# A change to a kernel

A Trainium2 kernel in raw Bass. Each change is traced through the code before it is run; then its result is given, and at the end why.

## The inputs

From the reference program:

~~~python
kernel_name = 'mk_flamingo_gated_d2_seqx_r4_67c017'
~~~

The reference program's inputs, by name, type and shape:

~~~text
x: float32 [4, 512, 512]
ctx_512: float32 [4, 512, 128]
g_xattn: float32 [2]
g_ffn: float32 [2]
L0_xattn_Wq: float32 [2048, 512]
L0_xattn_w_kc_q: float32 [16, 128, 384]
L0_xattn_w_kc_kv: float32 [16, 128, 128]
L0_xattn_W_qr: float32 [16, 384, 64]
L0_xattn_W_kr: float32 [16, 128, 64]
L0_xattn_Wo: float32 [512, 2048]
L0_ffn_lut: float32 [16]
L0_ffn_gate_idx: int32 [1376, 512]
L0_ffn_up_idx: int32 [1376, 512]
L0_ffn_down_idx: int32 [512, 1376]
L1_xattn_Wq: float32 [128, 128]
L1_xattn_Wk: float32 [128, 128]
L1_xattn_gamma_raw: float32 []
L1_ffn_gate_w: float32 [64, 512]
L1_ffn_w_gate: float32 [64, 512, 256]
L1_ffn_w_up: float32 [64, 512, 256]
L1_ffn_w_down: float32 [64, 256, 512]
~~~

## The kernel

This version passes the check below. Parts that the changes do not touch are left out, as marked.

~~~python
from contextlib import ExitStack
import numpy as np
import concourse.bass as bass
from concourse import mybir
ALU = mybir.AluOpType
ACT = mybir.ActivationFunctionType
F32 = mybir.dt.float32
F32R = mybir.dt.float32r
BF16 = mybir.dt.bfloat16
I32 = mybir.dt.int32
U32 = mybir.dt.uint32
AX = mybir.AxisListType.X
P = 128
BATCH, SEQ, DIM = 4, 512, 512
T = BATCH * SEQ
TILES = T // P
KT = DIM // P
SEQ_T = SEQ // P
# ... lines 19 to 22 left out
FT = (INTER + P - 1) // P
# ... lines 24 to 32 left out
EXPERTS, CHOSEN, CAP, FE = 64, 8, 256, 256
FET = FE // P
HALVES = CAP // P
# ... lines 36 to 38 left out
def need(eng, sem, n):
    if isinstance(n, int) and n <= 0:
        return
    eng.wait_ge(sem, n)
def stand(eng):
    eng.nop(nofuse=True)
class Chain:
    def __init__(self, eng, sem, base=0):
        self.eng, self.sem, self.base, self.n = eng, sem, base, 0
    def add(self, ins):
        ins.then_inc(self.sem, 1)
        self.n += 1
        return self.n
    def now(self):
        self.eng.wait_ge(self.sem, self.base + self.n)
    def link(self, ins):
        self.add(ins)
        self.now()
def scoped(nc, stack):
    def sb(name, shape, dt=F32):
        return stack.enter_context(nc.sbuf_tensor(name, shape, dt))
    def banks(name, n):
        return [stack.enter_context(nc.psum_tensor(f"{name}{i}", [P, 512], F32)) for i in range(n)]
    def sem(name):
        return stack.enter_context(nc.semaphore(name))
    return sb, banks, sem
def split_product(pe, out, a_parts, b_parts, start, stop, before_low=None):
    (a_hi, a_lo), (b_hi, b_lo) = a_parts, b_parts
    pe.matmul(out, a_hi, b_hi, start=start, stop=False)
    pe.matmul(out, a_lo, b_hi, start=False, stop=False)
    if before_low is not None:
        before_low()
    return pe.matmul(out, a_hi, b_lo, start=False, stop=stop)
# ... lines 72 to 81 left out
def phase_prepare(nc, a, x_sb, xT, kvT, kv, ident, g):
    with ExitStack() as stack:
        sb, banks, sem = scoped(nc, stack)
        GROUP = HEADS // BATCH
# ... lines 86 to 95 left out
        stats = sb("stats1", [P, TILES, 6])
        mv = sb("mv1", [P, TILES, 2])
        ve = sb("ve1", [P, TILES])
        half = sb("half1", [P, SEQ_T])
        rstd = sb("rstd1", [P, TILES])
        xn = sb("xn1", [P, 4, DIM])
        ps = banks("prep", 8)
# ... lines 103 to 134 left out
        block = stack.enter_context(nc.Block())
# ... lines 136 to 165 left out
        def _(pool):
            pool.memset(half[:, :], -0.5).then_inc(s_half, 1)
            pool.wait_ge(s_half, 1)
            for b in range(BATCH):
                pool.wait_ge(s_var, b + 1)
                lo = b * SEQ_T
                pool.tensor_tensor(rstd[:, lo:lo + SEQ_T], ve[:, lo:lo + SEQ_T], half[:, :], ALU.pow)\
                    .then_inc(s_rstd, 1)
# ... lines 174 to 245 left out
        def _(dve):
# ... lines 247 to 261 left out
            for b in range(BATCH):
# ... lines 263 to 265 left out
                ins = dve.tensor_tensor(tmp[:, r, H:], tok[:, r, 0:H], stab[:, :, H:], ALU.mult)
# ... lines 267 to 287 left out
            ch.add(dve.tensor_tensor(g["mix"][:, 0:1], g["tmp"][:, 1:2], g["th"][:, 1:2], ALU.mult))
            ch.link(dve.tensor_tensor(g["tmp"][:, 2:3], g["tmp"][:, 0:1], g["th"][:, 1:2], ALU.mult))
            ch.add(dve.tensor_scalar(g["mix"][:, 1:2], g["tmp"][:, 2:3], 0.25, None, ALU.mult))
def phase_attention(nc, a, x_sb, xT, kvT, kv, ident, g):
    with ExitStack() as stack:
        sb, banks, sem = scoped(nc, stack)
# ... lines 294 to 307 left out
        nmax = sb("nmax", [P, 2, SEQ_T])
# ... lines 309 to 313 left out
        kept = sb("kept", [P, SEQ])
        top8 = sb("top8", [P, 8])
# ... lines 316 to 331 left out
        block = stack.enter_context(nc.Block())
        TOPK_OPS = 2 * ROUNDS + 2
# ... lines 334 to 337 left out
        def loop(eng, body):
            body(0)
            with eng.Fori(1, HEADS - 1) as i:
                body(i)
            body(HEADS - 1)
# ... lines 343 to 366 left out
            def body(h):
                weights(h)
# ... lines 369 to 422 left out
            def exps(u, b, js):
                for j in js:
                    act.wait_ge(s["max_done"], u * 4 + j + 1)
                    if j == 0:
                        need(act, s["t_full"], u * 4 - 4)
                    act.activation(attn[:, b % 2, j, :], ps_s[j % 2][:, :], ACT.Exp, bias=nmax[:, b % 2, j:j + 1],
                                   accum_out=esum[:, b % 2, j:j + 1]).then_inc(s["exp_done"], 1)
# ... lines 430 to 594 left out
        def _(dve):
            def rope_ab(u, r):
                dve.wait_ge(s["ab_full"], u * 2 + r + 1)
                need(dve, s["ab_add"], u * 2)
                for t, tab in (((0, 0), (3, QT + 1)), ((1, QT), (2, 1)))[r]:
                    ins = dve.tensor_tensor(prod[:, t, :], ps_r[r][:, :], rot[:, tab, :], ALU.mult)
                ins.then_inc(s["a_mul" if r == 0 else "b_mul"], 1)
            def rope_c(u):
                need(dve, s["c_add"], u)
                for t in range(2):
                    dve.wait_ge(s["cc_full"], u * 2 + t + 1)
                    ins = dve.tensor_tensor(prod[:, 4 + t, :], ps_r[t][:, :], rot[:, 2 + QT * t, :], ALU.mult)
# ... lines 607 to 623 left out
            def topk(h, n):
                base = h * TOPK_OPS
# ... lines 626 to 670 left out
            def body(h):
                for b in range(BATCH):
                    u = h * 4 + b
                    first = isinstance(h, int) and u == 0
                    last = isinstance(h, int) and u == UNITS - 1
# ... lines 676 to 692 left out
                        add_out(u - 1, (b - 1) % 4, (0, 1, 2))
                    if not last:
                        rope_c(u + 1)
                    if not first:
                        add_out(u - 1, (b - 1) % 4, (3,))
# ... lines 698 to 704 stand in the diff
        xT = sb("xT2", [P, 2, KT, SEQ], F32R)
# ... lines 706 to 712 stand in the diff
        stats = sb("stats2", [P, SEQ_T, 6])
        mv = sb("mv2", [P, SEQ_T, 2])
# ... lines 715 to 728 stand in the diff
            body(0)
            with eng.Fori(1, BATCH - 1) as b:
                body(b)
            body(BATCH - 1)
        def last(b):
            return isinstance(b, int) and b == BATCH - 1
        @block.sync
        def _(sp):
# ... lines 737 to 748 stand in the diff
            def gate_up(b, f):
                n = b * FT + f
# ... lines 751 to 761 stand in the diff
                n = b * FT + f
                pe.wait_ge(s["h_lo"], n + 1)
                pe.wait_ge(s["d_lo"], n + 1)
                if f == 0:
                    need(pe, s["o_add"], b * SEQ_T)
                for j in range(SEQ_T):
                    q = slice(j * P, (j + 1) * P)
# ... lines 769 to 786 stand in the diff
                n = b * FT + f
                i = [f in tiles for tiles in w_group].index(True)
                act.wait_ge(s_w[i], 16 * len(w_group[i]))
                need(act, s["u_full"], n if f == 0 else n - 1)
                act.activation(gu[:, f % 2, 0, :], lw[:, f, 0:GU_W], ACT.Copy).then_inc(s["gu_hi"], 1)
            def high_d(b, f):
                n = b * FT + f
                need(act, s["down"], n if f == 0 else n - 1)
                act.activation(dn[:, f % 2, 0, :], lw[:, f, GU_W:], ACT.Copy).then_inc(s["d_hi"], 1)
            def evac_x(b):
                for j in range(SEQ_T):
                    act.wait_ge(s["xt_full"], b * SEQ_T + j + 1)
                    act.activation(xT[:, 0, :, j * P:(j + 1) * P],
                                   ps_x[j][:, :].rearrange("p (k c) -> p k c", k=KT), ACT.Copy)\
                        .then_inc(s["xt_evac"], 1)
# ... lines 802 to 827 stand in the diff
                pool.wait_ge(s["var"], b + 1)
                pool.tensor_tensor(rstd[:, :], ve[:, :], half[:, :], ALU.pow).then_inc(s["rstd"], 1)
            def low_parts(b, f):
                n = b * FT + f
                pool.wait_ge(s["gu_hi"], n + 1)
                pool.tensor_tensor(gu[:, f % 2, 1, :], lw[:, f, 0:GU_W], gu[:, f % 2, 0, :], ALU.subtract)\
                    .then_inc(s["gu_lo"], 1)
# ... lines 835 to 853 stand in the diff
                return x_sb[:, bass.ds(b * SEQ_T + j, 1), :].rearrange("p o d -> p (o d)")
            def variance(b):
                ch = Chain(dve, s["ch"], b * STATS)
                norm_stats(dve, ch, [x_tile(b, j) for j in range(SEQ_T)], stats, mv, ve).then_inc(s["var"], 1)
# ... lines 858 to 863 stand in the diff
            def low_x(b):
                for j in range(SEQ_T):
                    dve.wait_ge(s["xt_evac"], b * SEQ_T + j + 1)
                    part = slice(j * P, (j + 1) * P)
                    dve.tensor_tensor(xT[:, 1, :, part], ps_x[j][:, :].rearrange("p (k c) -> p k c", k=KT),
                                      xT[:, 0, :, part], ALU.subtract).then_inc(s["x_lo"], 1)
# ... lines 870 to 1059 stand in the diff
                        ch.add(dve.max(top8[:, j, :], logit[:, j, :]))
                    ch.now()
                    dve.tensor_scalar(nmax[:, :], top8[:, :, 0], -1.0, None, ALU.mult).then_inc(s["nmax"], 1)
                    for j in range(SEQ_T):
                        ch.add(dve.match_replace(rest[:, j, :], top8[:, j, :], logit[:, j, :], LOWEST))
# ... lines 1065 to 1081 stand in the diff
                        ch.add(dve.scalar_tensor_tensor(w[:, j, :], prob[:, j, :], rden[:, j:j + 1], valid[:, j, :],
# ... lines 1083 to 1093 stand in the diff
        GROUP = 4
        raw = {w: sb("raw_" + w, [P, 2, KT * FE]) for w in "gud"}
        cut = {w: sb("cut_" + w, [P, 2, 2, KT * FE], F32R) for w in "gud"}
        slots = sb("slots", [P, CAP])
        slotsb = sb("slotsb", [P, CAP], BF16)
# ... lines 1099 to 1111 left out
        th = sb("th_e", [P, FET * CAP])
        u = sb("u_e", [P, FET * CAP])
        hT = sb("hT_e", [P, FET * CAP])
        hcut = sb("hcut", [P, 2, FET * CAP], F32R)
        y = sb("y_e", [P, 2, HALVES, DIM])
        ps_tab, ps_g, ps_u = banks("ps_tgu", 3)
        ps_x = banks("ps_xg", 2)
# ... lines 1119 to 1121 left out
        s = {n: sem("e_" + n) for n in """const slots cur_made pick_made tab_full tab_read ch tabled xt_full xt_evac
            gu_full tanh_done u_made h_made y_full y_evac scat out g_hi g_lo u_hi u_lo d_hi d_lo h_hi h_lo x_lo""".split()}
        block = stack.enter_context(nc.Block())
        def loop(eng, body):
            body(0)
            with eng.Fori(1, EXPERTS // GROUP - 1) as i:
                body(i)
            body(EXPERTS // GROUP - 1)
        def last_group(i):
            return isinstance(i, int) and i > 0
# ... lines 1132 to 1134 left out
        def _(sp):
            def body(i):
                for q in range(GROUP):
                    e, k = i * GROUP + q, q % 2
                    one = bass.ds(e, 1)
                    for w, name, n in (("g", "w_gate", KT), ("u", "w_up", KT), ("d", "w_down", FET)):
                        need(sp, s[w + "_hi"], e - 1)
                        need(sp, s[w + "_lo"], e - 1)
                        sp.dma_start(raw[w][:, k, :].rearrange("p (k f) -> p k f", k=n),
                                     a[name][one, :, :].rearrange("o (k p) f -> p (o k) f", p=P)).then_inc(s_w[k], 16)
# ... lines 1145 to 1149 left out
        def _(pool):
# ... lines 1151 to 1189 left out
            def body(i):
                for q in range(GROUP):
                    if not (isinstance(i, int) and i == 0 and q == 0):
                        scatter(i, q, 1)
                    if not (last_group(i) and q == GROUP - 1):
                        low_part("g", i, q, 1)
                        low_part("u", i, q, 1)
                    if not (last_group(i) and q >= GROUP - 2):
                        gather(i, q, 2)
# ... lines 1199 to 1201 left out
        def _(pe):
            def tabulate(i, q, ahead):
# ... lines 1204 to 1206 left out
                for n in range(HALVES):
                    for t in range(TILES):
                        mm = pe.matmul(ps_tab[:, n * 6:(n + 1) * 6], pick[:, k, t, n * P:(n + 1) * P],
# ... lines 1210 to 1254 left out
            def body(i):
                for q in range(GROUP):
                    gate_up(i, q)
                    if not (last_group(i) and q >= GROUP - 2):
                        tabulate(i, q, 2)
                    if not (last_group(i) and q == GROUP - 1):
                        turn(i, q, 1)
                    down(i, q)
            loop(pe, body)
        @block.scalar
        def _(act):
# ... lines 1266 to 1279 left out
            def body(i):
# ... lines 1281 to 1303 left out
        def _(dve):
# ... lines 1305 to 1308 left out
                dve.tensor_copy(cur[:, k, :], r["place"][:, :, one].rearrange("p t o -> p (t o)"))\
                    .then_inc(s["cur_made"], 1)
                dve.tensor_copy(vals[:, k, :, 0:3], r["parts"][:, :, :, one].rearrange("p t c o -> p t (c o)"))\
# ... lines 1312 to 1316 left out
            PER = 5
            def make_table(i, q, ahead):
# ... lines 1319 to 1340 left out
            def low_part_x(i, q, ahead):
                e = i * GROUP + q + ahead
                dve.wait_ge(s["xt_evac"], e * 2 + 2)
                for n in range(HALVES):
                    half = slice(n * P, (n + 1) * P)
                    ins = dve.tensor_tensor(xgT[:, 1, :, half], ps_x[n][:, :].rearrange("p (k c) -> p k c", k=KT),
                                            xgT[:, 0, :, half], ALU.subtract)
                ins.then_inc(s["x_lo"], 1)
            dve.wait_ge(s["const"], 8)
# ... lines 1350 to 1358 left out
            def body(i):
                for q in range(GROUP):
                    e = i * GROUP + q
                    dve.wait_ge(s["tanh_done"], e + 1)
                    dve.scalar_tensor_tensor(u[:, :], th[:, :], 1.0, ps_g[:, :], ALU.add, ALU.mult)\
                        .then_inc(s["u_made"], 1)
                    dve.wait_ge(s["gu_full"], e * 2 + 2)
# ... lines 1366 to 1378 stand in the diff
def build(nc, a, out):
    with ExitStack() as stack:
        def sb(name, shape, dt=F32):
            return stack.enter_context(nc.sbuf_tensor(name, shape, dt))
        ident = sb("ident", [P, P])
        g = {"raw": sb("g_raw", [P, 5]), "th": sb("g_th", [P, 5]), "tmp": sb("g_tmp", [P, 3]),
             "mix": sb("g_mix", [P, 2]), "lut": sb("g_lut", [P, LUT])}
        with nc.semaphore("s_ident") as s_ident, nc.Block() as block:
            @block.gpsimd
            def _(pool):
                pool.memset(ident[:, :], 0.0).then_inc(s_ident, 1)
                pool.wait_ge(s_ident, 1)
                pool.affine_select(out=ident[:, :], in_=ident[:, :], compare_op=ALU.not_equal, fill=1.0, base=0,
                                   pattern=[[-1, P]], channel_multiplier=1).then_inc(s_ident, 1)
        with nc.sbuf_tensor("x_sb", [P, TILES, DIM], F32) as x_sb:
            with nc.sbuf_tensor("xT", [P, KT, T], F32) as xT:
# ... lines 1395 to 1405 stand in the diff
    f = np.arange(length, dtype=np.float32)[:, None] * inv[None, :]
    return np.repeat(np.sin(f), 2, axis=-1), np.repeat(np.cos(f), 2, axis=-1)
def tables():
    half = D_CQ // 2
    sin, cos = rope(SEQ, D_CQ)
    sign = np.where(np.arange(D_CQ) < half, -1.0, 1.0).astype(np.float32)
    cols = latent_columns()
# ... lines 1413 to 1417 left out
def latent_columns():
    half = D_CQ // 2
    a, rest = np.arange(P), np.arange(P, half)
    return [a, a + half, np.concatenate([rest, rest + half]), np.concatenate([rest + half, rest])]
def kernel(**inputs):
# ... lines 1423 to 1425 left out
    cols = latent_columns()
    pad = lambda m: np.concatenate([m, np.full((FT * P - INTER, m.shape[1]), LUT, m.dtype)])
    by_tile = lambda m: pad(m).reshape(FT, P, KT, P).transpose(3, 0, 2, 1).reshape(P, FT, KT * P)
    down = pad(v["L0_ffn_down_idx"].T).reshape(FT, P, DIM).transpose(1, 0, 2)
# ... lines 1430 to 1459 left out
~~~

## The check

Each version is built for the chip and then run in the instruction-level simulator with its race detector on. The run must end, and the outputs must be finite and agree with the reference within bounds. A version can fail by a data race, a semaphore race, a deadlock, NaN or inf, wrong values, a read of memory that it has not written, or a refusal by the build. The simulator fills memory that was never written with NaN and refuses most reads of bytes that still belong to an earlier tile.

## Change 1, to the kernel above

~~~diff
--- before.py
+++ after.py
@@ -698,7 +698,7 @@
             loop(dve, body)
             low_part(ctx, ps_t[1], "ctx", UNITS - 1)
             add_out(UNITS - 1, 3, range(4))
-def phase_swiglu(nc, a, x_sb, ident, g):
+def phase_swiglu_mix(nc, a, x_sb, ident, g, r):
     with ExitStack() as stack:
         sb, banks, sem = scoped(nc, stack)
         lw = sb("lw", [P, FT, F_W])
@@ -706,7 +706,7 @@
         gu = sb("gu", [P, 2, 2, GU_W], F32R)
         dn = sb("dn", [P, 2, 2, DIM], F32R)
         hcut = sb("hcut2", [P, 2, 2, SEQ], F32R)
-        th = sb("th2", [P, 2, SEQ])
+        th = sb("th2", [P, SEQ])
         u = sb("u2", [P, SEQ])
         h = sb("h2", [P, SEQ])
         xn = sb("xn2", [P, SEQ_T, DIM])
@@ -715,14 +715,43 @@
         ve = sb("ve2", [P, SEQ_T])
         half = sb("half2", [P, SEQ_T])
         rstd = sb("rstd2", [P, SEQ_T])
-        ps_g = banks("ps_g", 2)
-        ps_u = banks("ps_u", 2)
+        kept = sb("kept_m", [P, SEQ_T, SEQ])
+        stats3 = sb("stats3", [P, SEQ_T, 6])
+        mv3 = sb("mv3", [P, SEQ_T, 2])
+        ve3 = sb("ve3", [P, SEQ_T])
+        rstd3 = sb("rstd3", [P, SEQ_T])
+        scl = sb("scl", [P, SEQ_T])
+        shift = sb("shift", [P, SEQ_T])
+        xnT = sb("xnT", [P, SEQ_T, DIM])
+        gw = sb("gw", [P, KT, EXPERTS])
+        logit = sb("logit", [P, SEQ_T, EXPERTS])
+        rest = sb("rest", [P, SEQ_T, EXPERTS])
+        top8 = sb("rtop8", [P, SEQ_T, 8])
+        nmax = sb("rnmax", [P, SEQ_T])
+        prob = sb("prob", [P, SEQ_T, EXPERTS])
+        psum_e = sb("psum_e", [P, SEQ_T])
+        rden = sb("rden", [P, SEQ_T])
+        sel = sb("sel", [P, SEQ_T, EXPERTS])
+        selb = sb("selb", [P, SEQ_T, EXPERTS], BF16)
+        valid = sb("valid", [P, SEQ_T, EXPERTS])
+        taken = sb("taken", [P, EXPERTS])
+        takenb = sb("takenb", [P, EXPERTS], BF16)
+        count = sb("count", [P, EXPERTS])
+        posp = sb("posp", [P, SEQ_T, EXPERTS])
+        w = sb("rw", [P, SEQ_T, EXPERTS])
+        before = sb("before", [P, P], BF16)
+        ones = sb("ones", [P, P], BF16)
+        zeros = sb("zeros", [P, DIM])
+        ps_g, ps_u = banks("ps_gu", 2)
         ps_o = banks("ps_o", SEQ_T)
-        ps_x = (ps_g[1], ps_u[1], ps_g[0], ps_u[0])
+        ps_m = banks("ps_m", 2)
+        ps_x = (ps_m[0], ps_m[1], ps_g, ps_u)
         w_group = (range(0, 1), range(1, 2), range(2, 5), range(5, FT))
         s_w = [sem(f"f_w{i}") for i in range(len(w_group))]
         s = {n: sem("f_" + n) for n in """half ch var rstd xn_made xt_full xt_evac x_lo gu_hi gu_lo d_hi d_lo
-            g_full u_full tanh_done u_made h_made h_hi h_lo down o_add""".split()}
+            g_full u_full tanh_done u_made h_made h_hi h_lo down o_add
+            kept_in gw_in const a_full a_used m_var m_rstd m_ch x_new m_xn xn_out acc_out m_xt_full m_xt_evac
+            l_full nmax prob_done selb_made p_full routed""".split()}
         block = stack.enter_context(nc.Block())
         STATS = 2 * SEQ_T
         def loop(eng, body):
@@ -737,12 +766,28 @@
             for i, tiles in enumerate(w_group):
                 for f in tiles:
                     sp.dma_start(lw[:, f, :], a["lutw"][:, f * F_W:(f + 1) * F_W]).then_inc(s_w[i], 16)
+            sp.dma_start(gw[:, :, :], a["gw"]).then_inc(s["gw_in"], 16)
+            sp.wait_ge(s["const"], 4)
+            for k in range(HALVES):
+                sp.dma_start(a["acc"][T + k * P:T + (k + 1) * P, :], zeros[:, :]).then_inc(s["acc_out"], 16)
+            for m in range(BATCH):
+                need(sp, s["x_new"], m * SEQ_T)
+                sp.dma_start(kept[:, :, :], a["kept"][m * SEQ_T:(m + 1) * SEQ_T].rearrange("i p n -> p i n"))\
+                    .then_inc(s["kept_in"], 16)
+                rows = slice(m * SEQ, (m + 1) * SEQ)
+                sp.wait_ge(s["x_new"], (m + 1) * SEQ_T)
+                sp.dma_start(a["acc"][rows].rearrange("(i p) d -> p i d", p=P), x_sb[:, m * SEQ_T:(m + 1) * SEQ_T, :])\
+                    .then_inc(s["acc_out"], 16)
+                sp.wait_ge(s["m_xn"], (m + 1) * SEQ_T)
+                sp.dma_start(a["xn"][rows].rearrange("(i p) d -> p i d", p=P), xn[:, :, :]).then_inc(s["xn_out"], 16)
+            sp.wait_ge(s["acc_out"], 16 * (HALVES + BATCH))
+            sp.wait_ge(s["xn_out"], 16 * BATCH)
         @block.tensor
         def _(pe):
             def turn(b, js):
                 for j in js:
                     pe.wait_ge(s["xn_made"], b * SEQ_T + j + 1)
-                    need(pe, s["h_made"], b * FT - (1 if j < 2 else 0))
+                    need(pe, s["routed"] if j < 2 else s["h_made"], b - 1 if j < 2 else b * FT)
                     for k in range(KT):
                         tr = pe.transpose(ps_x[j][:, k * P:(k + 1) * P], xn[:, j, k * P:(k + 1) * P], ident[:, :])
                     tr.then_inc(s["xt_full"], 1)
@@ -751,11 +796,11 @@
                 if f == 0:
                     pe.wait_ge(s["x_lo"], b * SEQ_T + SEQ_T)
                 pe.wait_ge(s["gu_lo"], n + 1)
-                need(pe, s["h_made"], n if f == 0 else n - 1)
-                for m, (ps, full) in enumerate(((ps_g, "g_full"), (ps_u, "u_full"))):
+                for m, (ps, full, used) in enumerate(((ps_g, "g_full", "u_made"), (ps_u, "u_full", "h_made"))):
+                    need(pe, s[used], n)
                     for k in range(KT):
                         cols = slice((m * KT + k) * P, (m * KT + k + 1) * P)
-                        mm = split_product(pe, ps[f % 2][:, :], (gu[:, f % 2, 0, cols], gu[:, f % 2, 1, cols]),
+                        mm = split_product(pe, ps[:, :], (gu[:, f % 2, 0, cols], gu[:, f % 2, 1, cols]),
                                            (xT[:, 0, k, :], xT[:, 1, k, :]), k == 0, k == KT - 1)
                     mm.then_inc(s[full], 1)
             def down(b, f):
@@ -769,18 +814,72 @@
                     mm = split_product(pe, ps_o[j][:, :], (hcut[:, f % 2, 0, q], hcut[:, f % 2, 1, q]),
                                        (dn[:, f % 2, 0, :], dn[:, f % 2, 1, :]), f == 0, f == FT - 1)
                 mm.then_inc(s["down"], 1)
+            def turn_kept(m, js):
+                pe.wait_ge(s["kept_in"], m * 16 + 16)
+                for j in js:
+                    if j >= 2:
+                        pe.wait_ge(s["a_used"], m * SEQ_T + j - 1)
+                    for k in range(SEQ_T):
+                        tr = pe.transpose(ps_m[j % 2][:, k * P:(k + 1) * P], kept[:, k, j * P:(j + 1) * P], ident[:, :])
+                    tr.then_inc(s["a_full"], 1)
+            def turn_mixed(m, js):
+                for j in js:
+                    pe.wait_ge(s["m_xn"], m * SEQ_T + j + 1)
+                    if j < 2:
+                        pe.wait_ge(s["a_used"], m * SEQ_T + j + 3)
+                    else:
+                        pe.wait_ge(s["m_xt_evac"], m * SEQ_T + j - 1)
+                    for k in range(KT):
+                        tr = pe.transpose(ps_m[j % 2][:, k * P:(k + 1) * P], xn[:, j, k * P:(k + 1) * P], ident[:, :])
+                    tr.then_inc(s["m_xt_full"], 1)
+            def logits(m):
+                pe.wait_ge(s["m_xt_evac"], m * SEQ_T + SEQ_T)
+                for j in range(SEQ_T):
+                    for k in range(KT):
+                        mm = pe.matmul(ps_m[0][:, j * EXPERTS:(j + 1) * EXPERTS], xnT[:, j, k * P:(k + 1) * P],
+                                       gw[:, k, :], start=(k == 0), stop=(k == KT - 1))
+                mm.then_inc(s["l_full"], 1)
+            def places(m):
+                pe.wait_ge(s["selb_made"], m + 1)
+                for j in range(SEQ_T):
+                    out = ps_m[1][:, j * EXPERTS:(j + 1) * EXPERTS]
+                    pe.matmul(out, before[:, :], selb[:, j, :], start=True, stop=False)
+                    for k in range(j):
+                        pe.matmul(out, ones[:, :], selb[:, k, :], start=False, stop=False)
+                    mm = pe.matmul(out, ones[:, :], takenb[:, :], start=False, stop=True)
+                mm.then_inc(s["p_full"], 1)
             turn(0, range(SEQ_T))
+            pe.wait_ge(s["gw_in"], 16)
+            pe.wait_ge(s["const"], 5)
             def body(b):
+                mix = not (isinstance(b, int) and b == 0)
                 for f in range(FT):
                     gate_up(b, f)
+                    if mix and f == 1:
+                        turn_kept(b - 1, (0, 1))
+                    if mix and f == 7:
+                        turn_mixed(b - 1, (0, 1))
+                    if mix and f == 8:
+                        logits(b - 1)
+                    if mix and f == 9:
+                        places(b - 1)
                     if f == FT - 1 and not last(b):
                         turn(b + 1, (0, 1))
                     if f > 0:
                         down(b, f - 1)
+                    if mix and f == 3:
+                        turn_kept(b - 1, (2, 3))
+                    if mix and f == 7:
+                        turn_mixed(b - 1, (2, 3))
                 if not last(b):
                     turn(b + 1, (2, 3))
                 down(b, FT - 1)
             loop(pe, body)
+            m = BATCH - 1
+            turn_kept(m, range(SEQ_T))
+            turn_mixed(m, range(SEQ_T))
+            logits(m)
+            places(m)
         @block.scalar
         def _(act):
             def high_gu(b, f):
@@ -802,26 +901,44 @@
             high_gu(0, 0)
             high_d(0, 0)
             evac_x(0)
+            def evac_mixed(m, js):
+                for j in js:
+                    act.wait_ge(s["m_xt_full"], m * SEQ_T + j + 1)
+                    act.activation(xnT[:, j, :], ps_m[j % 2][:, :], ACT.Copy).then_inc(s["m_xt_evac"], 1)
+            def exps(m):
+                act.wait_ge(s["nmax"], m + 1)
+                for j in range(SEQ_T):
+                    act.activation(prob[:, j, :], logit[:, j, :], ACT.Exp, bias=nmax[:, j:j + 1],
+                                   accum_out=psum_e[:, j:j + 1]).then_inc(s["prob_done"], 1)
             def body(b):
+                mix = not (isinstance(b, int) and b == 0)
                 for f in range(FT):
                     n = b * FT + f
+                    if mix and f == 9:
+                        exps(b - 1)
                     if f < FT - 1:
                         high_gu(b, f + 1)
                     act.wait_ge(s["g_full"], n + 1)
-                    need(act, s["u_made"], n if f == 0 else n - 1)
-                    act.activation(th[:, f % 2, :], ps_g[f % 2][:, :], ACT.Tanh, scale=0.5)\
+                    need(act, s["u_made"], n)
+                    act.activation(th[:, :], ps_g[:, :], ACT.Tanh, scale=0.5)\
                         .then_inc(s["tanh_done"], 1)
                     if f == FT - 1 and not last(b):
                         high_gu(b + 1, 0)
                     act.wait_ge(s["h_made"], n + 1)
                     need(act, s["down"], n if f == 0 else n - 1)
                     act.activation(hcut[:, f % 2, 0, :], h[:, :], ACT.Copy).then_inc(s["h_hi"], 1)
+                    if mix and f == 7:
+                        evac_mixed(b - 1, (0, 1))
                     if f < FT - 1:
                         high_d(b, f + 1)
+                    if mix and f == 7:
+                        evac_mixed(b - 1, (2, 3))
                 if not last(b):
                     evac_x(b + 1)
                     high_d(b + 1, 0)
             loop(act, body)
+            evac_mixed(BATCH - 1, range(SEQ_T))
+            exps(BATCH - 1)
         @block.gpsimd
         def _(pool):
             def inverse_root(b):
@@ -835,19 +952,36 @@
                 pool.wait_ge(s["d_hi"], n + 1)
                 pool.tensor_tensor(dn[:, f % 2, 1, :], lw[:, f, GU_W:], dn[:, f % 2, 0, :], ALU.subtract)\
                     .then_inc(s["d_lo"], 1)
+            def inverse_root_mixed(n):
+                pool.wait_ge(s["m_var"], n + 1)
+                pool.tensor_tensor(rstd3[:, :], ve3[:, :], half[:, :], ALU.pow).then_inc(s["m_rstd"], 1)
             pool.memset(half[:, :], -0.5).then_inc(s["half"], 1)
             pool.wait_ge(s["half"], 1)
             inverse_root(0)
             low_parts(0, 0)
+            pool.memset(zeros[:, :], 0.0).then_inc(s["const"], 1)
+            pool.memset(ones[:, :], 1.0).then_inc(s["const"], 1)
+            pool.memset(takenb[:, :], 0.0).then_inc(s["const"], 1)
+            pool.memset(taken[:, :], 0.0).then_inc(s["const"], 1)
+            pool.wait_ge(s["const"], 4)
+            pool.affine_select(out=before[:, :], in_=ones[:, :], compare_op=ALU.is_gt, fill=0.0, base=0,
+                               pattern=[[1, P]], channel_multiplier=-1).then_inc(s["const"], 1)
             def body(b):
+                mix = not (isinstance(b, int) and b == 0)
                 for f in range(FT):
                     if f < FT - 1:
                         low_parts(b, f + 1)
-                    if f == 3 and not last(b):
+                    if mix and f == 0:
+                        inverse_root_mixed(b * 2 - 2)
+                    if mix and f == 5:
+                        inverse_root_mixed(b * 2 - 1)
+                    if f == 7 and not last(b):
                         inverse_root(b + 1)
                 if not last(b):
                     low_parts(b + 1, 0)
             loop(pool, body)
+            inverse_root_mixed(BATCH * 2 - 2)
+            inverse_root_mixed(BATCH * 2 - 1)
         @block.vector
         def _(dve):
             def x_tile(b, j):
@@ -858,6 +992,8 @@
                 assert ch.n == STATS
             def normed(b):
                 dve.wait_ge(s["rstd"], b + 1)
+                need(dve, s["xn_out"], b * 16 - 16)
+                need(dve, s["m_xt_full"], b * SEQ_T - SEQ_T)
                 for j in range(SEQ_T):
                     dve.tensor_scalar(xn[:, j, :], x_tile(b, j), mv[:, j, 0:1], rstd[:, j:j + 1],
                                       ALU.subtract, ALU.mult).then_inc(s["xn_made"], 1)
@@ -870,190 +1006,63 @@
             variance(0)
             normed(0)
             low_x(0)
-            def body(b):
-                for f in range(FT):
-                    n = b * FT + f
-                    dve.wait_ge(s["tanh_done"], n + 1)
-                    dve.scalar_tensor_tensor(u[:, :], th[:, f % 2, :], 1.0, ps_g[f % 2][:, :], ALU.add, ALU.mult)\
-                        .then_inc(s["u_made"], 1)
-                    dve.wait_ge(s["u_full"], n + 1)
-                    dve.wait_ge(s["u_made"], n + 1)
-                    dve.scalar_tensor_tensor(h[:, :], u[:, :], 0.5, ps_u[f % 2][:, :], ALU.mult, ALU.mult)\
-                        .then_inc(s["h_made"], 1)
-                    dve.wait_ge(s["h_hi"], n + 1)
-                    dve.tensor_tensor(hcut[:, f % 2, 1, :], h[:, :], hcut[:, f % 2, 0, :], ALU.subtract)\
-                        .then_inc(s["h_lo"], 1)
-                    if f == 2 and not last(b):
-                        variance(b + 1)
-                    if f == 5 and not last(b):
-                        normed(b + 1)
-                if not last(b):
-                    low_x(b + 1)
-                dve.wait_ge(s["down"], b * FT + FT)
-                for j in range(SEQ_T):
-                    dve.scalar_tensor_tensor(x_tile(b, j), ps_o[j][:, :], g["th"][:, 2:3], x_tile(b, j),
-                                             ALU.mult, ALU.add).then_inc(s["o_add"], 1)
-            loop(dve, body)
-def phase_mix_route(nc, a, x_sb, ident, g, r):
-    with ExitStack() as stack:
-        sb, banks, sem = scoped(nc, stack)
-        kept = sb("kept_m", [P, 2, SEQ_T, SEQ])
-        stats = sb("stats", [P, SEQ_T, 6])
-        mv = sb("mv", [P, SEQ_T, 2])
-        ve = sb("ve", [P, SEQ_T])
-        half = sb("half", [P, SEQ_T])
-        rstd = sb("rstd", [P, SEQ_T])
-        scl = sb("scl", [P, SEQ_T])
-        shift = sb("shift", [P, SEQ_T])
-        xn = sb("xn", [P, SEQ_T, DIM])
-        xnT = sb("xnT", [P, SEQ_T, DIM])
-        gw = sb("gw", [P, KT, EXPERTS])
-        logit = sb("logit", [P, SEQ_T, EXPERTS])
-        rest = sb("rest", [P, SEQ_T, EXPERTS])
-        top8 = sb("rtop8", [P, SEQ_T, 8])
-        nmax = sb("rnmax", [P, SEQ_T])
-        prob = sb("prob", [P, SEQ_T, EXPERTS])
-        psum_e = sb("psum_e", [P, SEQ_T])
-        rden = sb("rden", [P, SEQ_T])
-        sel = sb("sel", [P, SEQ_T, EXPERTS])
-        selb = sb("selb", [P, SEQ_T, EXPERTS], BF16)
-        valid = sb("valid", [P, SEQ_T, EXPERTS])
-        taken = sb("taken", [P, EXPERTS])
-        takenb = sb("takenb", [P, EXPERTS], BF16)
-        count = sb("count", [P, EXPERTS])
-        posp = sb("posp", [P, SEQ_T, EXPERTS])
-        w = sb("rw", [P, SEQ_T, EXPERTS])
-        before = sb("before", [P, P], BF16)
-        ones = sb("ones", [P, P], BF16)
-        zeros = sb("zeros", [P, DIM])
-        ps_a = banks("ps_a", 2)
-        ps_x = banks("ps_x", 4)
-        ps_l, ps_p = banks("ps_l", 2)
-        s_kept = [sem(f"m_kept{j}") for j in range(2)]
-        s = {n: sem("m_" + n) for n in """gw_in const consts a_full a_used var rstd ch x_new xn_made xn_out acc_out xt_full
-            xt_evac l_full nmax prob_done selb_made p_full stage moe_const zero_out""".split()}
-        block = stack.enter_context(nc.Block())
-        def x_tile(b, j):
-            return x_sb[:, bass.ds(b * SEQ_T + j, 1), :].rearrange("p o d -> p (o d)")
-        @block.sync
-        def _(sp):
-            sp.dma_start(gw[:, :, :], a["gw"]).then_inc(s["gw_in"], 16)
-            with sp.Fori(0, BATCH // 2) as i:
-                for j in range(2):
-                    sp.wait_ge(s["x_new"], i * 2 * SEQ_T)
-                    sp.dma_start(kept[:, j, :, :],
-                                 a["kept"][bass.ds((i * 2 + j) * SEQ_T, SEQ_T), :, :].rearrange("i p n -> p i n"))\
-                        .then_inc(s_kept[j], 16)
-                for j in range(2):
-                    b = i * 2 + j
-                    sp.wait_ge(s["x_new"], b * SEQ_T + SEQ_T)
-                    sp.dma_start(a["acc"][bass.ds(b * SEQ, SEQ), :].rearrange("(i p) d -> p i d", p=P),
-                                 x_sb[:, bass.ds(b * SEQ_T, SEQ_T), :]).then_inc(s["acc_out"], 16)
-                    sp.wait_ge(s["xn_made"], b * SEQ_T + SEQ_T)
-                    sp.dma_start(a["xn"][bass.ds(b * SEQ, SEQ), :].rearrange("(i p) d -> p i d", p=P),
-                                 xn[:, :, :]).then_inc(s["xn_out"], 16)
-            sp.wait_ge(s["consts"], 5)
-            for k in range(HALVES):
-                sp.dma_start(a["acc"][T + k * P:T + (k + 1) * P, :], zeros[:, :]).then_inc(s["zero_out"], 16)
-            sp.wait_ge(s["zero_out"], 16 * HALVES)
-            sp.wait_ge(s["acc_out"], 16 * BATCH)
-            sp.wait_ge(s["xn_out"], 16 * BATCH)
-        @block.gpsimd
-        def _(pool):
-            pool.memset(half[:, :], -0.5).then_inc(s["consts"], 1)
-            pool.memset(zeros[:, :], 0.0).then_inc(s["consts"], 1)
-            pool.memset(ones[:, :], 1.0).then_inc(s["consts"], 1)
-            pool.memset(takenb[:, :], 0.0).then_inc(s["consts"], 1)
-            pool.memset(taken[:, :], 0.0).then_inc(s["consts"], 1)
-            pool.wait_ge(s["consts"], 5)
-            pool.affine_select(out=before[:, :], in_=ones[:, :], compare_op=ALU.is_gt, fill=0.0, base=0,
-                               pattern=[[1, P]], channel_multiplier=-1).then_inc(s["consts"], 1)
-            with pool.Fori(0, BATCH) as b:
-                for n in range(2):
-                    pool.wait_ge(s["var"], b * 2 + n + 1)
-                    pool.tensor_tensor(rstd[:, :], ve[:, :], half[:, :], ALU.pow).then_inc(s["rstd"], 1)
-        @block.tensor
-        def _(pe):
-            pe.wait_ge(s["gw_in"], 16)
-            pe.wait_ge(s["consts"], 6)
-            with pe.Fori(0, BATCH // 2) as i:
-                for slot in range(2):
-                    b = i * 2 + slot
-                    pe.wait_ge(s_kept[slot], i * 16 + 16)
-                    for j in range(SEQ_T):
-                        if j < 2:
-                            pe.wait_ge(s["a_used"], b * SEQ_T)
-                        else:
-                            pe.wait_ge(s["a_used"], b * SEQ_T + j - 1)
-                        for k in range(SEQ_T):
-                            tr = pe.transpose(ps_a[j % 2][:, k * P:(k + 1) * P], kept[:, slot, k, j * P:(j + 1) * P],
-                                              ident[:, :])
-                        tr.then_inc(s["a_full"], 1)
-                    for j in range(SEQ_T):
-                        pe.wait_ge(s["xn_made"], b * SEQ_T + j + 1)
-                        pe.wait_ge(s["xt_evac"], b * SEQ_T)
-                        for k in range(KT):
-                            tr = pe.transpose(ps_x[j][:, k * P:(k + 1) * P], xn[:, j, k * P:(k + 1) * P], ident[:, :])
-                        tr.then_inc(s["xt_full"], 1)
-                    for j in range(SEQ_T):
-                        pe.wait_ge(s["xt_evac"], b * SEQ_T + j + 1)
-                        for k in range(KT):
-                            mm = pe.matmul(ps_l[:, j * EXPERTS:(j + 1) * EXPERTS], xnT[:, j, k * P:(k + 1) * P],
-                                           gw[:, k, :], start=(k == 0), stop=(k == KT - 1))
-                        mm.then_inc(s["l_full"], 1)
-                    pe.wait_ge(s["selb_made"], b + 1)
-                    for j in range(SEQ_T):
-                        out = ps_p[:, j * EXPERTS:(j + 1) * EXPERTS]
-                        pe.matmul(out, before[:, :], selb[:, j, :], start=True, stop=False)
-                        for k in range(j):
-                            pe.matmul(out, ones[:, :], selb[:, k, :], start=False, stop=False)
-                        mm = pe.matmul(out, ones[:, :], takenb[:, :], start=False, stop=True)
-                    mm.then_inc(s["p_full"], 1)
-        @block.scalar
-        def _(act):
-            with act.Fori(0, BATCH) as b:
-                for j in range(SEQ_T):
-                    act.wait_ge(s["xt_full"], b * SEQ_T + j + 1)
-                    act.activation(xnT[:, j, :], ps_x[j][:, :], ACT.Copy).then_inc(s["xt_evac"], 1)
-                for j in range(SEQ_T):
-                    act.wait_ge(s["nmax"], b + 1)
-                    act.activation(prob[:, j, :], logit[:, j, :], ACT.Exp, bias=nmax[:, j:j + 1],
-                                   accum_out=psum_e[:, j:j + 1]).then_inc(s["prob_done"], 1)
-        @block.vector
-        def _(dve):
-            PER = 50
-            with dve.Fori(0, BATCH // 2) as i:
-                for slot in range(2):
-                    b = i * 2 + slot
-                    ch = Chain(dve, s["ch"], b * PER)
-                    tiles = [x_tile(b, j) for j in range(SEQ_T)]
-                    norm_stats(dve, ch, tiles, stats, mv, ve).then_inc(s["var"], 1)
-                    dve.wait_ge(s["rstd"], b * 2 + 1)
-                    ch.link(dve.tensor_scalar(shift[:, :], rstd[:, :], g["mix"][:, 0:1], None, ALU.mult))
+            SCALE, VAR2, SELECT, PLACE, ROUTE_OPS = 8, 15, 23, 34, 49
+            def chain(m, at):
+                return Chain(dve, s["m_ch"], m * ROUTE_OPS + at)
+            def add_columns(m, js):
+                for j in js:
+                    dve.wait_ge(s["a_full"], m * SEQ_T + j + 1)
+                    dve.scalar_tensor_tensor(x_tile(m, j), ps_m[j % 2][:, :], g["mix"][:, 1:2], x_tile(m, j),
+                                             ALU.mult, ALU.add).then_inc(s["a_used"], 1)
+            def add_rows(m, js):
+                for j in js:
+                    dve.wait_ge(s["a_used"], m * SEQ_T + j + 1)
+                    dve.scalar_tensor_tensor(x_tile(m, j), kept[:, j, :], g["mix"][:, 1:2], x_tile(m, j),
+                                             ALU.mult, ALU.add).then_inc(s["x_new"], 1)
+            def mixing(m, step):
+                tiles = [x_tile(m, j) for j in range(SEQ_T)]
+                if step == 0:
+                    dve.wait_ge(s["o_add"], m * SEQ_T + SEQ_T)
+                    stand(dve)
+                    ch = chain(m, 0)
+                    norm_stats(dve, ch, tiles, stats3, mv3, ve3).then_inc(s["m_var"], 1)
+                    assert ch.n == SCALE
+                if step == 1:
+                    ch = chain(m, SCALE)
+                    dve.wait_ge(s["m_rstd"], m * 2 + 1)
+                    ch.link(dve.tensor_scalar(shift[:, :], rstd3[:, :], g["mix"][:, 0:1], None, ALU.mult))
                     ch.link(dve.tensor_scalar(scl[:, :], shift[:, :], 1.0, None, ALU.add))
-                    ch.link(dve.scalar_tensor_tensor(shift[:, :], shift[:, :], -1.0, mv[:, :, 0], ALU.mult, ALU.mult))
+                    ch.link(dve.scalar_tensor_tensor(shift[:, :], shift[:, :], -1.0, mv3[:, :, 0], ALU.mult, ALU.mult))
                     for j in range(SEQ_T):
                         ch.add(dve.tensor_scalar(tiles[j], tiles[j], scl[:, j:j + 1], shift[:, j:j + 1],
                                                  ALU.mult, ALU.add))
                     ch.now()
+                    assert ch.n == VAR2 - SCALE
+                if step == 2:
+                    add_columns(m, (0, 1))
+                if step == 3:
+                    add_rows(m, (0, 1))
+                if step == 4:
+                    add_columns(m, (2, 3))
+                    add_rows(m, (2, 3))
+                if step == 5:
+                    dve.wait_ge(s["x_new"], m * SEQ_T + SEQ_T)
+                    stand(dve)
+                    ch = chain(m, VAR2)
+                    norm_stats(dve, ch, tiles, stats3, mv3, ve3).then_inc(s["m_var"], 1)
+                    assert ch.n == SELECT - VAR2
+                if step == 6:
+                    dve.wait_ge(s["m_rstd"], m * 2 + 2)
+                    if isinstance(m, int):
+                        need(dve, s["xn_out"], m * 16)
                     for j in range(SEQ_T):
-                        dve.wait_ge(s["a_full"], b * SEQ_T + j + 1)
-                        dve.scalar_tensor_tensor(tiles[j], ps_a[j % 2][:, :], g["mix"][:, 1:2], tiles[j],
-                                                 ALU.mult, ALU.add).then_inc(s["a_used"], 1)
-                    for j in range(SEQ_T):
-                        dve.wait_ge(s["a_used"], b * SEQ_T + j + 1)
-                        dve.scalar_tensor_tensor(tiles[j], kept[:, slot, j, :], g["mix"][:, 1:2], tiles[j],
-                                                 ALU.mult, ALU.add).then_inc(s["x_new"], 1)
-                    dve.wait_ge(s["x_new"], b * SEQ_T + SEQ_T)
-                    stand(dve)
-                    norm_stats(dve, ch, tiles, stats, mv, ve).then_inc(s["var"], 1)
-                    dve.wait_ge(s["rstd"], b * 2 + 2)
-                    dve.wait_ge(s["xn_out"], b * 16)
-                    for j in range(SEQ_T):
-                        dve.tensor_scalar(xn[:, j, :], tiles[j], mv[:, j, 0:1], rstd[:, j:j + 1],
-                                          ALU.subtract, ALU.mult).then_inc(s["xn_made"], 1)
-                    dve.wait_ge(s["l_full"], b * SEQ_T + SEQ_T)
-                    ch.link(dve.tensor_copy(logit[:, :, :], ps_l[:, 0:SEQ_T * EXPERTS]
+                        dve.tensor_scalar(xn[:, j, :], tiles[j], mv3[:, j, 0:1], rstd3[:, j:j + 1],
+                                          ALU.subtract, ALU.mult).then_inc(s["m_xn"], 1)
+            def routing(m, step):
+                if step == 8:
+                    ch = chain(m, SELECT)
+                    dve.wait_ge(s["l_full"], m + 1)
+                    ch.link(dve.tensor_copy(logit[:, :, :], ps_m[0][:, 0:SEQ_T * EXPERTS]
                                             .rearrange("p (j e) -> p j e", j=SEQ_T)))
                     stand(dve)
                     for j in range(SEQ_T):
@@ -1065,17 +1074,22 @@
                     ch.now()
                     ch.link(dve.tensor_tensor(sel[:, :, :], rest[:, :, :], logit[:, :, :], ALU.not_equal))
                     dve.tensor_copy(selb[:, :, :], sel[:, :, :]).then_inc(s["selb_made"], 1)
-                    dve.wait_ge(s["p_full"], b + 1)
-                    places = ps_p[:, 0:SEQ_T * EXPERTS].rearrange("p (j e) -> p j e", j=SEQ_T)
+                    ch.link(dve.tensor_reduce(count[:, :], sel[:, :, :].rearrange("p j e -> p e j"), AX, ALU.add))
+                    assert ch.n == PLACE - SELECT
+                if step == 9:
+                    ch = chain(m, PLACE)
+                    dve.wait_ge(s["p_full"], m + 1)
+                    places = ps_m[1][:, 0:SEQ_T * EXPERTS].rearrange("p (j e) -> p j e", j=SEQ_T)
                     ch.link(dve.scalar_tensor_tensor(valid[:, :, :], places, float(CAP), sel[:, :, :],
                                                      ALU.is_lt, ALU.mult))
-                    ch.link(dve.scalar_tensor_tensor(posp[:, :, :], places, 1.0, valid[:, :, :], ALU.add, ALU.mult))
-                    ch.add(dve.tensor_scalar(r["place"][:, bass.ds(b * SEQ_T, SEQ_T), :], posp[:, :, :], -1.0, None,
+                    dve.scalar_tensor_tensor(posp[:, :, :], places, 1.0, valid[:, :, :], ALU.add, ALU.mult)\
+                        .then_inc(s["routed"], 1)
+                    dve.wait_ge(s["routed"], m + 1)
+                    ch.add(dve.tensor_scalar(r["place"][:, bass.ds(m * SEQ_T, SEQ_T), :], posp[:, :, :], -1.0, None,
                                              ALU.add))
-                    ch.link(dve.tensor_reduce(count[:, :], sel[:, :, :].rearrange("p j e -> p e j"), AX, ALU.add))
                     ch.link(dve.tensor_tensor(taken[:, :], taken[:, :], count[:, :], ALU.add))
-                    ch.link(dve.tensor_copy(takenb[:, :], taken[:, :]))
-                    dve.wait_ge(s["prob_done"], b * SEQ_T + SEQ_T)
+                    ch.add(dve.tensor_copy(takenb[:, :], taken[:, :]))
+                    dve.wait_ge(s["prob_done"], m * SEQ_T + SEQ_T)
                     ch.link(dve.reciprocal(rden[:, :], psum_e[:, :]))
                     ch.link(dve.tensor_scalar(rden[:, :], rden[:, :], g["th"][:, 3:4], None, ALU.mult))
                     for j in range(SEQ_T):
@@ -1083,11 +1097,44 @@
                                                         ALU.mult, ALU.mult))
                     ch.now()
                     for part in range(3):
-                        dst = r["parts"][:, bass.ds(b * SEQ_T, SEQ_T), part, :]
+                        dst = r["parts"][:, bass.ds(m * SEQ_T, SEQ_T), part, :]
                         ch.link(dve.tensor_copy(dst, w[:, :, :]))
                         if part < 2:
                             ch.link(dve.tensor_tensor(w[:, :, :], w[:, :, :], dst, ALU.subtract))
-                    assert ch.n == PER, ch.n
+                    assert ch.n == ROUTE_OPS - PLACE
+            def body(b):
+                mix = not (isinstance(b, int) and b == 0)
+                for f in range(FT):
+                    n = b * FT + f
+                    dve.wait_ge(s["tanh_done"], n + 1)
+                    dve.scalar_tensor_tensor(u[:, :], th[:, :], 1.0, ps_g[:, :], ALU.add, ALU.mult)\
+                        .then_inc(s["u_made"], 1)
+                    dve.wait_ge(s["u_full"], n + 1)
+                    dve.wait_ge(s["u_made"], n + 1)
+                    dve.scalar_tensor_tensor(h[:, :], u[:, :], 0.5, ps_u[:, :], ALU.mult, ALU.mult)\
+                        .then_inc(s["h_made"], 1)
+                    dve.wait_ge(s["h_hi"], n + 1)
+                    dve.tensor_tensor(hcut[:, f % 2, 1, :], h[:, :], hcut[:, f % 2, 0, :], ALU.subtract)\
+                        .then_inc(s["h_lo"], 1)
+                    if mix:
+                        mixing(b - 1, f)
+                    if f == 7 and not last(b):
+                        variance(b + 1)
+                    if f == 8 and not last(b):
+                        normed(b + 1)
+                    if mix:
+                        routing(b - 1, f)
+                if not last(b):
+                    low_x(b + 1)
+                dve.wait_ge(s["down"], b * FT + FT)
+                for j in range(SEQ_T):
+                    dve.scalar_tensor_tensor(x_tile(b, j), ps_o[j][:, :], g["th"][:, 2:3], x_tile(b, j),
+                                             ALU.mult, ALU.add).then_inc(s["o_add"], 1)
+            dve.wait_ge(s["const"], 5)
+            loop(dve, body)
+            for step in range(FT):
+                mixing(BATCH - 1, step)
+                routing(BATCH - 1, step)
 def phase_experts(nc, a, ident, g, r, out):
     with ExitStack() as stack:
         sb, banks, sem = scoped(nc, stack)
@@ -1366,13 +1413,13 @@
                     dve.wait_ge(s["u_made"], e + 1)
                     dve.scalar_tensor_tensor(hT[:, :], u[:, :], 0.5, ps_u[:, :], ALU.mult, ALU.mult)\
                         .then_inc(s["h_made"], 1)
+                    if not (last_group(i) and q >= GROUP - 2):
+                        make_table(i, q, 2)
                     dve.wait_ge(s["h_hi"], e + 1)
                     dve.tensor_tensor(hcut[:, 1, :], hT[:, :], hcut[:, 0, :], ALU.subtract).then_inc(s["h_lo"], 1)
                     if not (last_group(i) and q == GROUP - 1):
                         low_part_x(i, q, 1)
                         low_part_d(i, q, 1)
-                    if not (last_group(i) and q >= GROUP - 2):
-                        make_table(i, q, 2)
                     if not (last_group(i) and q >= GROUP - 3):
                         make_pick(i, q, 3)
             loop(dve, body)
@@ -1395,11 +1442,10 @@
                 with nc.sbuf_tensor("kvT", [P, 2, T], F32R) as kvT, nc.sbuf_tensor("kv", [P, TILES, D_C], F32) as kv:
                     phase_prepare(nc, a, x_sb, xT, kvT, kv, ident, g)
                     phase_attention(nc, a, x_sb, xT, kvT, kv, ident, g)
-            phase_swiglu(nc, a, x_sb, ident, g)
             with nc.sbuf_tensor("place", [P, TILES, EXPERTS], F32) as place, \
                     nc.sbuf_tensor("parts", [P, TILES, 3, EXPERTS], BF16) as parts:
                 r = {"place": place, "parts": parts}
-                phase_mix_route(nc, a, x_sb, ident, g, r)
+                phase_swiglu_mix(nc, a, x_sb, ident, g, r)
                 phase_experts(nc, a, ident, g, r, out)
 def rope(length, dim):
     inv = (1.0 / 10000.0 ** (np.arange(0, dim, 2, dtype=np.float32) / np.float32(dim))).astype(np.float32)
~~~

### Trace

1. Hunks in order.
- `phase_swiglu` becomes `phase_swiglu_mix`, with `r` added.
- `th` loses its double buffer. `kept` and the mix and routing buffers join this phase. PSUM becomes `ps_g`, `ps_u`, `ps_o` x4, `ps_m` x2, with `ps_x = (ps_m[0], ps_m[1], ps_g, ps_u)`. About twenty semaphores are added.
- SP: `gw`, zero rows, and per m the `kept`, `acc` and `xn` DMAs.
- PE: `turn`, `gate_up` waits, `turn_kept`, `turn_mixed`, `logits`, `places`, and a tail.
- ACT: `evac_mixed`, `exps`, single `th`.
- Pool: `inverse_root_mixed`, constants, `inverse_root` moved to f 7.
- DVE: `normed` waits, `mixing` and `routing` steps, chain counts, a tail. `phase_mix_route` is removed.
- Experts: `make_table` moves ahead of the `h_hi` wait.
- `build`: `place` and `parts` now live through this phase.

2. Space. Banks: 2+4+2 = 8, exactly the eight available. The SBUF total depends on FT and `LUT`; the lines of `INTER` and `LUT` are left out. Steps reach f = 9, so FT is at least 10. With FT = 11 and F_W = 1536, `lw` takes 67584 B. `x_sb`+`ident` 33280, `xT` 16384, `gu` 16384, `dn`+`hcut` 16384, `th/u/h` 6144, `xn/kept/xnT` 24576, `gw` 1024, seven [4,64] fp32 7168, `selb` 512, `taken/takenb/count` 640, `before/ones` 512, `zeros` 2048, `place/parts` 10240. The sum is 202880, plus about 1 KiB of small tiles and `lut`, against about 208 KiB usable. That fits under this assumed FT; the exact total cannot be formed.

3. Chain counts. `norm_stats` adds 8 (`assert ch.n == STATS`). Step 1 adds 3+4 = 7, reaching 15 = VAR2. Step 5 adds 8, reaching 23 = SELECT. Step 8 adds 1+4+4+1+1 = 11, reaching 34 = PLACE. Step 9 adds 1+1+1+1+2+4+5 = 15, reaching 49 = ROUTE_OPS. The old 50 had `posp` in the chain; it now increments `routed`. Every chain segment ends in a `link` or `now`, so each base is met by known increments only.

4. Single `th` and `ps_g`. ACT tanh at n waits `need(act, s["u_made"], n)`, so DVE has finished reading `th` of n-1. PE writes `ps_g` after `u_made >= n` and `ps_u` after `h_made >= n`. The ACT read of `ps_g` precedes `u_made` through `tanh_done`. `high_gu(f+1)` waits `u_full >= n`, so `gu` of f-1 is free. Closed.

5. `ps_m` in body b = 1 (m = 0).
- `turn(1,(0,1))` filled both banks. `gate_up(1,0)` waits `x_lo >= 8`, so DVE has read them.
- `turn_kept(0,(0,1))` at f 1 writes them. At f 3, j = 2 waits `a_used >= 1` and j = 3 waits 2, given by DVE step 2.
- `turn_mixed` j = 0 and 1 wait `a_used` 3 and 4. j = 2 and 3 wait `m_xt_evac` 1 and 2.
- `logits` waits `m_xt_evac >= 4`, which frees both banks from ACT. `places` waits `selb_made >= 1`.
- `turn(2,(0,1))` waits `routed >= 1`. `posp` carries that increment and is the last read of `ps_m[1]`; the `logit` copy of `ps_m[0]` was linked earlier.
Each bank handover has a wait.

6. Tail: does `turn_kept(3, ...)` overwrite banks still being read? j = 0 and 1 have no bank wait, and no `turn` runs in the last body. PE has, however, just run `down(3, FT-1)`, which waits `h_lo` of the last f. With FT = 11 that increment follows DVE's own `dve.wait_ge(s["routed"], m + 1)` at f 9, so `posp` of m = 2 is complete. With FT = 10 `h_lo` of f 9 would precede routing step 9 and the closure would fail. FT's value is left out, but the padding of a 512-wide SwiGLU and the step layout point to 11. This is a small residual risk.

7. `xn` has two uses. DVE step 6 skips the `xn_out` wait for a symbolic m. For b = 2, m = 1 would need 16; `normed(2)` in body 1 already waited `b * 16 - 16` = 16. For b = 1 nothing precedes. The last body has int m = 2 and waits 32; the tail waits 48. `normed(b+1)` waits `xn_out >= 16b` and `m_xt_full >= 4b`, so both mixed readers are done. Step 6 overwrites the FFN's `xn` after `low_x(b)`, whose `xt_evac` waits imply the transposes finished. In the tail, `routing(2, 8)` waited `l_full`, which follows all `turn_mixed(2)`. Closed.

8. `kept`. SP reloads after `x_new >= 4m`. The fourth increment follows `a_full` of all four transposes and every `add_rows`. DVE's read of `kept` is ordered after the DMA through PE's `kept_in` wait and `a_full`. Only one `kept` DMA is in flight, and likewise one `xn` DMA. `acc_out` has several in flight but is waited on only at 96, the full total, which meets the Trainium skill's DMA warning about a shared completion semaphore.

9. Deadlock through f 5 to 10. Pool f 5: `low_parts(6)`, then `m_var >= 2m+2` from DVE step 5; DVE step 6 at f 6 takes `m_rstd`. PE f 7: `gate_up`, `turn_mixed(0,1)`, `down(6)`, `turn_mixed(2,3)`. ACT f 7: evacuates (0,1), then `high_d(8)` needing `down` through f 6, then (2,3). The orders match. Pool f 7 finishes `low_parts(8)` after `high_d(8)`, then needs `var` from DVE f 7. DVE f 8: `normed` needs that `rstd` and the `xn` DMA, then `routing` needs `l_full`, issued by PE at f 8 once ACT f 7 is done. ACT f 9 `exps` needs `nmax` from DVE f 8. PE f 9 `places` needs `selb_made` from f 8. PE's turn needs `routed` from DVE f 9, behind `p_full`. No cycle appears.

10. Same-engine data on DVE. Step 0 waits `o_add`; step 2 follows `ch.now()`; rows wait `a_used`; step 5 waits `x_new`; `place` waits `routed`. `takenb` is rewritten after `p_full`, and its next PE read follows `selb_made`. `prob` and `psum_e` are rewritten only after the next `nmax`, later than DVE's linked reads. The Trainium skill warns that DRAIN does not cover read-after-write; each of these has a semaphore.

11. Constants. SP waits `const >= 4`, all four memsets; PE and DVE wait 5. SP's `lw` loads are issued before its wait, so pool's `low_parts(0, 0)` can proceed. The initial `taken` and `takenb` are covered.

12. Experts. `make_table(e+2)` now precedes `h_lo(e)`. PE runs `tabulate(i, q, 2)` after `gate_up` and before `down`, so `tab_full` does not need `h_lo(e)`. Could it wait for `scatter(e)`? Pool issues `gather(e+2)` before `scatter(e)`, and that gather needs the table, so no passing version could. The body of `make_table` is left out; whether a table slot leaned on the `h_hi` wait cannot be seen.

13. Weighing. No printed line gives a fault. The riskiest new access is PE's tail write of `ps_m`, closed by `h_lo` in `down` when FT exceeds 10. Residual risks are the unseen FT, the space total and the unseen `make_table`. The forecast is that it passes.

Verdict before the run: it passes the check (chance of passing: 80 in 100).

### Result

The version passed the check.

## Why change 1 passed

A near version deadlocked:

~~~text
DeadlockException: Deadlock detected!
simulate(): machine quiescent with 6 timeline(s) still parked — deadlock:
  Core 0: DVE waits for an instruction of its own.
  The program has branches, so an instruction said to be still to come may never run.
  Core 0: DVE is stuck at I-6598 (EventSemaphore, just before kernel.py:79): f_m_ch (Sem206) is 53 and must be >= 54. DVE I-6559 (BNStats, kernel.py:75) adds 1 on each pass of its loop, and DVE is stuck in that loop at I-6598; 146 more instructions would add to it.
[cut]
~~~

From that version to this one:

~~~diff
--- before.py
+++ after.py
@@ -1007,5 +1007,5 @@
             normed(0)
             low_x(0)
-            SCALE, VAR2, SELECT, PLACE, ROUTE_OPS = 8, 15, 23, 34, 50
+            SCALE, VAR2, SELECT, PLACE, ROUTE_OPS = 8, 15, 23, 34, 49
             def chain(m, at):
                 return Chain(dve, s["m_ch"], m * ROUTE_OPS + at)
@@ -1102,5 +1102,5 @@
                         if part < 2:
                             ch.link(dve.tensor_tensor(w[:, :, :], w[:, :, :], dst, ALU.subtract))
-                    assert ch.n == ROUTE_OPS - PLACE - 1, ch.n
+                    assert ch.n == ROUTE_OPS - PLACE
             def body(b):
                 mix = not (isinstance(b, int) and b == 0)
~~~

Five chained segments per mixed batch share `f_m_ch`, and each starts from `m * ROUTE_OPS + at`. The constant must therefore equal the increments of one mixed batch.

The printed code adds 8+7+8+11+15 = 49: `assert ch.n == SCALE`, then the offsets 15, 23 and 34, then `assert ch.n == ROUTE_OPS - PLACE`. The `posp` instruction left the chain for `.then_inc(s["routed"], 1)`, which takes the old 50 down to 49. `ROUTE_OPS = ... 49` keeps this version right.

The near version has 50, and its assert `ch.n == ROUTE_OPS - PLACE - 1` accepts the same 15 increments, so the build did not catch it. Batch m = 0 has base 0 and passes. Batch m = 1 starts at base 50 with the semaphore at 49. After four BNStats it holds 53, while `now()` waits for 50+4 = 54. That is the message's "53 and must be >= 54". DVE alone would produce the missing increment, after the wait. The rule, a wait base equal to the increments really made, comes from the code and the message. (`norm_stats`' body is left out; four BNStats before the wait is inferred from 53.)

The other risk, reuse of `ps_m`, is held by `x_lo`, `a_used`, `m_xt_evac` and `routed`, and in PE's tail by the `h_lo` wait in `down`.

The trace in hindsight. The forecast was right. Step 3 decided it: it recounted all five segments to 49, including "The old 50 had `posp` in the chain", the exact point where the near version fails. 

Step 2's SBUF sum and step 6's tail both assume FT = 11, which is not printed. The build settles that the space fits, and the pass with the race detector settles the tail for the real FT in the simulator. Step 12 leans on the left-out bodies of `make_table`, `scatter` and `gather`; the pass settles that doubt too, in the simulator. A chip run is not run.

To carry over. When an instruction moves from a counted semaphore chain to another semaphore and the chain's base is a per-iteration constant, recount every increment of one iteration against that constant; an assert with a stray `- 1` can hide the error until the second iteration.
